# A change to a kernel

A Trainium2 kernel in raw Bass. Each change is traced through the code before it is run; then its result is given, and at the end why.

## The inputs

The reference program's inputs, by name, type and shape:

~~~text
L0_attn_x: float32 [4, 1024, 256]
L0_attn_w_attn: float32 [768, 256]
L0_attn_w_proj: float32 [256, 256]
L0_ffn_gate_w: float32 [8, 256]
L0_ffn_gate_b: float32 [8]
L0_ffn_expert_bias: float32 [8]
L0_ffn_w1: float32 [8, 256, 1024]
L0_ffn_b1: float32 [8, 1024]
L0_ffn_w2: float32 [8, 1024, 256]
L0_ffn_b2: float32 [8, 256]
~~~

## The kernel

This version passes the check below. Parts that the changes do not touch are left out, as marked.

~~~python
from contextlib import ExitStack
import concourse.bass as bass
from concourse import mybir
F32 = mybir.dt.float32
F16 = mybir.dt.float16
BF16 = mybir.dt.bfloat16
I32 = mybir.dt.int32
ALU = mybir.AluOpType
ACT = mybir.ActivationFunctionType
X_AX = mybir.AxisListType.X
B, T, D = 4, 1024, 256
NT = B * T
NC = NT // 128
CPB = T // 128
H = 16
E = 8
F = 1024
NS = NT // 128 + E - 1
XSH = 10
R = 8
LAG = 12
NR = 8
NW = 8 * E
EXP = 255 << 23
C_ID, C_MASK, C_ME, C_MH, C_ONE, C_WT, C_SL, C_T, C_N = (0, 128, 256, 258, 266, 274, 282, 321, 322)
D_RST, D_P, D_C32, D_N = (0, 256, 384, 416)
class Count:
    def __init__(self, sem):
        self.sem, self.n = sem, 0
    def up(self):
        self.n += 1
        return self.sem
def on(c):
    return 0 <= c < NC
def n_inter(c):
    return c - c // CPB
def n_state(c):
    return c + 1 - (c + 1) // CPB
def program(nc, x, wall, wp, gb, eb, w1, b1, w2, b2, cst, cst2, tri, out):
    ctx = ExitStack()
    with ctx:
        def sb(name, shape, dt):
            return ctx.enter_context(nc.sbuf_tensor(name, shape, dt))
        def sem(name):
            return ctx.enter_context(nc.semaphore(name))
        PS = [ctx.enter_context(nc.psum_tensor(f"ps{i}", [128, 512], F32)) for i in range(8)]
        W = sb("W", [128, E * 8192], F16)
        ST = sb("ST", [128, 4096], F32)
        CT = sb("CT", [128, C_N], F32)
        XR = [sb(f"XR{i}", [128, 512], F32) for i in range(R)]
        xT = [sb(f"xT{i}", [128, 512], F16) for i in range(2)]
        WA = sb("WA", [128, 2, 2, 776], F16)
        AR = sb("AR", [128, 8960], F32)
        L = sb("L", [128, NC, E], F32)
        GBE = sb("GBE", [128, 2, E], F32)
# ... lines 56 to 60 left out
        DN = sb("DN", [128, 16], F32)
# ... lines 62 to 67 left out
        MX = sb("MX", [128, E, 2], F32)
        MM = sb("MM", [1, E, 2], F32)
        BM = sb("BM", [128, E], F32)
        BMD = sb("BMD", [8, 9], F32)
        EM = sb("EM", [128, E, 2], F32)
        EB = sb("EB", [128, E], F32)
        EH = sb("EH", [128, E], I32)
        SC = sb("SC", [128, E, 2], I32)
        SB = sb("SB", [128, E], I32)
        TAs = sb("TAs", [128, E, 2], I32)
        ni = sb("ni", [128, 4], I32)
        SI = sb("SI", [128, 4], I32)
        SV = sb("SV", [128, 4], I32)
        def ar(a, n, dt=F32):
            v = AR[:, a:a + n]
            return v if dt == F32 else v.bitcast(dt)
        def cc(a, n, p=128):
            return CT[0:p, a:a + n]
        def sv(i):
            return SV[:, i:i + 1].bitcast(F32)
        QK = [ar(512 * i, 512) for i in range(2)]
        HL = [ar(1024 + 512 * i, 512, F16).rearrange("p (s n) -> p s n", s=2) for i in range(2)]
        KM = [ar(2048 + 512 * i, 512, F16).rearrange("p (o s n) -> p o s n", o=2, s=2) for i in range(2)]
        S32 = [ar(3072 + 512 * i, 512) for i in range(4)]
        KT32 = [ar(5120 + 256 * i, 256) for i in range(2)]
        YT1 = ar(5632, 512)
        Y32 = ar(6144, 256)
        YT2 = ar(6400, 256)
        XN = ar(6656, 256)
        V32 = [ar(6912 + 512 * i, 512).rearrange("p (h e) -> p h e", h=16) for i in range(2)]
        T32 = ar(7936, 512).rearrange("p (g h e) -> p g h e", g=2, h=8)
        WPF = ar(8448, 512).rearrange("p (k n) -> p k n", k=2)
        X16 = [t[:, 0:256].bitcast(F16) for t in XR]
        WF = ar(0, 1552).rearrange("p (k n) -> p k n", k=2)
        SQ = ar(1552, 1552).rearrange("p (k n) -> p k n", k=2)
        ONF = ar(3200, 128)
        TRI = ar(3328, 128)
        ID32 = cc(C_ID, 128)
        PMX = PS[7][0:1, 256:512].rearrange("p (i n) -> p i n", i=2)
        PMA = PS[7][:, 0:2]
        PBX = PS[2][0:8, 0:128]
        PBA = PS[2][:, 128:136]
        PX = PS[7][:, 0:256].bitcast(F16)
        msk = cc(C_MASK, 128).rearrange("p (o n) -> p o n", o=1).broadcast_to((128, 4, 128))
        mh = cc(C_MH, 8).rearrange("p (o h z) -> p o h z", o=1, z=1).broadcast_to((128, 2, 8, 17))
        VA = ST[:, 0:2048]
        VX = ST[:, 2048:4096]
        R1 = VA[:, 0:256].rearrange("p (c e) -> p c e", e=E)
        R2 = VA[:, 256:512].rearrange("p (c e) -> p c e", e=E)
        O32 = VA[:, 512:768].rearrange("p (c e) -> p c e", e=E)
        TT = VA[:, 768:1024].rearrange("p (e c) -> p e c", e=E)
        PI = VA[:, 1024:1280].rearrange("p (e c) -> p e c", e=E)
        M1 = VA[:, 1280:1312]
        M2 = VA[:, 1312:1344]
        POS = VA[:, 1344:1376]
        POSI = VA[:, 1376:1408].bitcast(I32)
        SLI = VA[:, 1408:1440].bitcast(I32)
        PLI = VA[:, 1440:1472].bitcast(I32)
        NSI = VA[:, 1472:1480].bitcast(I32)
        NSF = VA[:, 1480:1488]
        CSF = VA[:, 1488:1496]
        BAS = VA[:, 1496:1504]
        O16 = VA[:, 1504:1632].bitcast(BF16)
        LC = VA[:, 1632:2048]
        GE = VX[:, 0:NS * 8].rearrange("p (s e) -> p s e", e=8)
        ESF = VX[:, 320:320 + NS]
        IDF = VX[:, 384:384 + NS]
        EQS = VX[:, 512:512 + 32 * NS // 2].bitcast(BF16).rearrange("p (c s) -> p c s", c=32)
        AO = ar(1536, 2048).bitcast(BF16).rearrange("p (c n) -> p c n", c=32)
        BO = ar(3584, 1248).bitcast(BF16)[:, 0:32 * 2 * NS].rearrange("p (c s) -> p c s", c=32)
        wt = cc(C_WT, 8).rearrange("p (o e) -> p o e", o=1).broadcast_to((128, NC, E))
        NG = 4
        XG = [ar(i * 512, 512) for i in range(NG)]
        B2 = ar(2048, 2048)
        OUT = [ar(4096 + i * 256, 256) for i in range(3)]
        RB = [ar(4864 + i * 256, 256) for i in range(3)]
        es, es8, ids = (ar(6656 + i * NS, NS, I32) for i in range(3))
        XT16 = [ar(6144 + i * 256, 256, F16) for i in range(2)]
        H32 = [ST[:, i * 512:(i + 1) * 512] for i in range(2)]
        HH = [ST[:, 2048 + i * 256:2304 + i * 256].bitcast(F16) for i in range(4)]
        HL2 = [ST[:, 3072 + i * 256:3328 + i * 256].bitcast(F16) for i in range(4)]
        PT = PS[6][:, 0:256].bitcast(F16)
        scr = nc.dram_tensor("scr", [NT, 512], F32, kind="Internal").ap()
        outr = out.rearrange("b t d -> (b t) d")
        xr = x.rearrange("b t d -> (b t) d")
        def bc(ap, n):
            return ap.rearrange("p (c o) -> p c o", o=1).broadcast_to((128, ap.shape[1], n))
        def bm(ap, n):
            return ap.rearrange("p (o c) -> p o c", o=1).broadcast_to((128, n, ap.shape[1]))
        def quarter(n):
            return (w1, w2)[n % 8 // 4][n // 8][:, n % 4 * 512:n % 4 * 512 + 512]
        def staged(n, half):
            o = half * 2048 + n % 4 * 512
            return ST[:, o:o + 512]
        def weights(n):
            ex, i, q = n // 8, n % 8 // 4, n % 4
            src = staged(n, 1)
            if i == 0:
                o = ex * 8192 + q * 512
                return src, W[:, o:o + 512], W[:, o + 2048:o + 2560]
            o = ex * 8192 + 4096 + q * 1024
            w = W[:, o:o + 1024].rearrange("p (f l n) -> p f l n", f=2, l=2)
            return src.rearrange("p (f n) -> p f n", f=2), w[:, :, 0], w[:, :, 1]
        def experts(engine, tile, unit, s):
            n = min(NR, NS - s)
            _, v = nc.values_load_multi_w_load_instructions(
                tile[0:1, s:s + n], engines=(engine,), min_val=0, max_val=(E - 1) * unit,
                skip_runtime_bounds_check_because="a slot's expert is a sum of E - 1 comparisons, each 0 or 1")
            return {s + i: v[i] for i in range(n)}
        d_x = [sem(f"d_x{i}") for i in range(R)]
        d_scr = [sem(f"d_scr{i}") for i in range(R)]
        d_wall, d_wp, d_cst, d_tri, d_small, d_cst2, d_b2 = (
            sem(n) for n in ("d_wall", "d_wp", "d_cst", "d_tri", "d_small", "d_cst2", "d_b2"))
        d_wm = [sem(f"d_wm{i}") for i in range(4)]
        d_ws = [sem(f"d_ws{i}") for i in range(4)]
        d_gat = [sem(f"d_gat{i}") for i in range(NG)]
        d_sca = [sem(f"d_sca{i}") for i in range(3)]
        p_ones, p_id, p_one16, p_tri, p_v32 = (sem(n) for n in ("p_ones", "p_id", "p_one16", "p_tri", "p_v32"))
        t_bmx, v_bmd, t_bma, v_eb1 = (sem(n) for n in ("t_bmx", "v_bmd", "t_bma", "v_eb1"))
        v_sq, t_sq, v_sv, a_wa, v_wa, v_bm = (sem(n) for n in ("v_sq", "t_sq", "v_sv", "a_wa", "v_wa", "v_bm"))
        names = ("na", "nn", "nb", "xh", "xl", "xt", "xTc", "qk", "relu", "exp", "phi", "hi", "lo", "km", "ktr", "kt",
                 "vg", "vh", "lg", "in", "st", "t32", "y1", "yt1", "y", "yt2", "y2", "pr", "res")
        S = {n: sem(f"s_{n}") for n in names}
        s_ = [sem(f"s_s{i}") for i in range(4)]
        sc_, pv_ = ([sem(f"s_{n}{i}") for i in range(2)] for n in ("sc", "pv"))
        v_wmx, a_wsc, a_whi, p_wlo = (sem(n) for n in ("v_wmx", "a_wsc", "a_whi", "p_wlo"))
        v_mx, t_mx, v_mm, t_mxa, v_sc, v_ffn = (sem(n) for n in ("v_mx", "t_mx", "v_mm", "t_mxa", "v_sc", "v_ffn"))
        v_o16, t_cnt, v_es, v_bo, t_ids, v_ids, v_xg0 = (
            sem(n) for n in ("v_o16", "t_cnt", "v_es", "v_bo", "t_ids", "v_ids", "v_xg0"))
        v_rb, t_tx, a_tx, v_out, t_g2 = (sem(f"f_{n}") for n in ("rb", "ptx", "tx", "out", "g2"))
        t_g1, v_h, a_hh, v_hl, t_hd = (sem(f"f_{n}") for n in ("g1", "h", "hh", "hl", "hd"))
        dv, po = Count(sem("dv")), Count(sem("po"))
        def sync(e):
            def load_x(c):
                if c >= R:
                    e.wait_ge(d_scr[c % R], 16 * (c // R))
                e.dma_start(XR[c % R][:, 256:512], xr[c * 128:(c + 1) * 128, :]).then_inc(d_x[c % R], 16)
            def load_max(n):
                if n >= 4:
                    e.wait_ge(v_wmx, n - 3)
                e.dma_start(staged(n, 0), quarter(n)).then_inc(d_wm[n % 4], 16)
            def load_split(n):
                if n >= 4:
                    e.wait_ge(p_wlo, n - 3)
                e.dma_start(staged(n, 1), quarter(n)).then_inc(d_ws[n % 4], 16)
            e.dma_start(WF, wall).then_inc(d_wall, 16)
            load_x(0)
            e.dma_start(CT[:, :], cst).then_inc(d_cst, 16)
            load_x(1)
            e.dma_start(TRI, tri).then_inc(d_tri, 16)
            e.dma_start(GBE[:, 0, :], gb).then_inc(d_small, 16)
            e.dma_start(GBE[:, 1, :], eb).then_inc(d_small, 16)
            e.dma_start(B1[:, :, :], b1).then_inc(d_small, 16)
            for n in range(4):
                load_max(n)
            for c in range(2, 4):
                load_x(c)
            e.dma_start(WPF, wp).then_inc(d_wp, 16)
            for c in range(4, R):
                load_x(c)
            for n in range(4):
                load_split(n)
            for p in range(NC + 5):
                if on(p - 5) and p - 5 + R < NC:
                    load_x(p - 5 + R)
                for n in (2 * p + 2, 2 * p + 3):
                    if 4 <= n < NW:
                        load_max(n)
                for n in (2 * p - 8, 2 * p - 7):
                    if 4 <= n < NW:
                        load_split(n)
                c = p - 4
                if on(c):
                    e.wait_ge(S["res"], c + 1)
                    e.dma_start(scr[c * 128:(c + 1) * 128, :], XR[c % R][:, :]).then_inc(d_scr[c % R], 16)
            e.wait_ge(p_wlo, NW)
            e.dma_start(LC, cst2).then_inc(d_cst2, 16)
            e.wait_ge(v_ids, 1)
            e.dma_start(B2, b2).then_inc(d_b2, 16)
        def tensor(e):
            e.wait_ge(p_ones, 1)
            e.wait_ge(v_sq, 1)
            for n0, n1, bank in ((0, 512, 0), (512, 776, 1)):
                for k in range(2):
                    a = e.matmul(PS[bank][:, 0:n1 - n0], ONF, SQ[:, k, n0:n1], start=(k == 0), stop=(k == 1))
            a.then_inc(t_sq, 1)
            def xt(c):
                e.wait_ge(S["xl"], c + 1)
                if c == 0:
                    e.wait_ge(p_id, 1)
                if c >= 1:
                    e.wait_ge(S["xTc"], c)
                if c // 4 >= 1:
                    e.wait_ge(v_sc, 3 * (c // 4) - 2)
                for i in range(4):
                    a = e.transpose(PX[:, i * 128:(i + 1) * 128], X16[c % R][:, i * 128:(i + 1) * 128], id16[:, :])
                a.then_inc(S["xt"], 1)
            def x_part(c, l, k):
                return xT[c % 2][:, l * 256 + k * 128:l * 256 + (k + 1) * 128]
            def qk(c):
                e.wait_ge(S["xTc"], c + 1)
                if c == 0:
                    e.wait_ge(v_wa, 1)
                if c >= 1:
                    e.wait_ge(S["kt"], c)
                for j in range(4):
                    n = 0
                    for k in range(2):
                        for xl_, wl in ((0, 0), (1, 0), (0, 1)):
                            n += 1
                            a = e.matmul(PS[0][:, j * 128:(j + 1) * 128], WA[:, wl, k, j * 128:(j + 1) * 128],
                                         x_part(c, xl_, k), start=(n == 1), stop=(n == 6))
                a.then_inc(S["qk"], 1)
            def vg(c):
                if c >= 1:
                    e.wait_ge(S["lg"], c)
                    e.wait_ge(S["vh"], c)
                n = 0
                for k in range(2):
                    for xl_, wl in ((0, 0), (0, 1), (1, 0)):
                        n += 1
                        a = e.matmul(PS[1][:, 0:264], x_part(c, xl_, k), WA[:, wl, k, 512:776],
                                     start=(n == 1), stop=(n == 6))
                a.then_inc(S["vg"], 1)
            def ktr(c):
                e.wait_ge(S["phi"], c + 1)
                for g in range(2):
                    a = e.transpose(PS[0][:, g * 128:(g + 1) * 128], QK[c % 2][:, 256 + g * 128:384 + g * 128], ID32)
                a.then_inc(S["ktr"], 1)
            def scores(c, i):
                e.wait_ge(S["km"], c + 1)
                if i == 0:
                    if c >= 1:
                        e.wait_ge(s_[2], c)
                        e.wait_ge(s_[3], c)
                else:
                    e.wait_ge(s_[0], c + 1)
                    e.wait_ge(s_[1], c + 1)
                for b in range(4):
                    g, o = b // 2, b % 2
                    for n, (kl, ql) in enumerate(((0, 0), (0, 1), (1, 0))):
                        for t in range(2):
                            r0 = 32 * (2 * i + t)
                            a = e.matmul(PS[3 + t][:, b * 128:(b + 1) * 128],
                                         KM[c % 2][r0:r0 + 32, o, kl, g * 128:(g + 1) * 128],
                                         HL[c % 2][r0:r0 + 32, ql, g * 128:(g + 1) * 128],
                                         start=(n == 0), stop=(n == 2))
                a.then_inc(sc_[i], 1)
            def inter(c):
                if c % CPB == 0:
                    return
                e.wait_ge(S["t32"], n_state(c - 1))
                for g in range(2):
                    for i in range(2):
                        j = 2 * g + i
                        a = e.matmul(PS[5][:, j * 128:(j + 1) * 128], T32[:, g, 4 * i:4 * i + 4, :],
                                     QK[c % 2][:, g * 128:(g + 1) * 128], start=False, stop=True,
                                     skip_group_check=True)
                a.then_inc(S["in"], 1)
            def pv(c, i):
                e.wait_ge(s_[2 * i], c + 1)
                e.wait_ge(s_[2 * i + 1], c + 1)
                if i == 0:
                    e.wait_ge(S["vh"], c + 1)
                    if c >= 1:
                        e.wait_ge(S["y1"], c)
                for g in range(2):
                    for t in range(2):
                        for o in range(2):
                            j, b = 2 * g + i, 2 * t + o
                            a = e.matmul(PS[5][32 * b:32 * b + 32, j * 128:(j + 1) * 128],
                                         V32[c % 2][:, 8 * g + 4 * i + b, :],
                                         S32[2 * i + t][:, (2 * g + o) * 128:(2 * g + o + 1) * 128],
                                         start=(j == 0), stop=True, skip_group_check=True)
                a.then_inc(pv_[i], 1)
            def st(c):
                if c % CPB == CPB - 1:
                    return
                e.wait_ge(S["kt"], c + 1)
                e.wait_ge(S["vh"], c + 1)
                if n_state(c) > 1:
                    e.wait_ge(S["t32"], n_state(c) - 1)
                for g in range(2):
                    a = e.matmul(PS[6][:, g * 136:(g + 1) * 136], KT32[c % 2][:, g * 128:(g + 1) * 128],
                                 V32[c % 2][:, 8 * g:8 * g + 8, 0:17], start=(c % CPB == 0 and g == 0),
                                 stop=True, skip_group_check=True)
                a.then_inc(S["st"], 1)
            def yt1(c):
                e.wait_ge(S["y1"], c + 1)
                if c == 0:
                    e.wait_ge(v_eb1, 1)
                if c >= 1:
                    e.wait_ge(S["res"], c)
                for j in range(4):
                    a = e.transpose(PS[2][:, j * 128:(j + 1) * 128], YT1[:, j * 128:(j + 1) * 128], ID32)
                a.then_inc(S["yt1"], 1)
            def yt2(c):
                e.wait_ge(S["y"], c + 1)
                for k in range(2):
                    a = e.transpose(PS[2][:, k * 128:(k + 1) * 128], Y32[:, k * 128:(k + 1) * 128], ID32)
                a.then_inc(S["yt2"], 1)
            def pr(c):
                e.wait_ge(S["y2"], c + 1)
                if c == 0:
                    e.wait_ge(d_wp, 16)
                for k in range(2):
                    a = e.matmul(PS[2][:, 256:512], YT2[:, k * 128:(k + 1) * 128], WPF[:, k, :],
                                 start=(k == 0), stop=(k == 1))
                a.then_inc(S["pr"], 1)
            def mx(p):
                if p % 4 or not 1 <= p // 4 <= E:
                    return
                ex = p // 4 - 1
                e.wait_ge(v_mx, ex + 1)
                e.wait_ge(S["xTc"], min(p, NC))
                for i in range(2):
                    a = e.transpose(PMX[:, i, :], MX[:, ex, i:i + 1], ID32)
                a.then_inc(t_mx, 1)
            def mxa(p):
                if p % 4 or not 1 <= p // 4 <= E:
                    return
                ex = p // 4 - 1
                e.wait_ge(v_mm, ex + 1)
                e.matmul(PMA, cc(C_MASK, 128, 1), MM[:, ex, :], start=True, stop=True).then_inc(t_mxa, 1)
            for p in range(NC + 5):
                if on(p - 3):
                    scores(p - 3, 0)
                if on(p - 4):
                    yt1(p - 4)
                if on(p - 1):
# ... lines 398 to 428 left out
            e.wait_ge(v_bo, 1)
            for c in range(NC):
                a = e.matmul(PS[1][:, 0:2 * NS], AO[:, c, :], BO[:, c, :], start=(c == 0), stop=(c == NC - 1))
            a.then_inc(t_ids, 1)
            def tx(s):
                e.wait_ge(d_gat[s % NG], 16 * (s // NG + 1))
                if s >= 1:
                    e.wait_ge(a_tx, s)
                x16 = XG[s % NG][:, 0:256].bitcast(F16)
                for i in range(4):
                    a = e.transpose(PT[:, i * 128:(i + 1) * 128], x16[:, i * 128:(i + 1) * 128], id16[:, :])
                a.then_inc(t_tx, 1)
            at = {}
            def expert(s):
                if s % NR == 0:
                    at.update(experts(mybir.EngineType.PE, es8, 8192, s))
# ... lines 445 to 461 left out
            def g2(s, f):
                h, fs = 2 * s + f // 4, slice(f % 4 * 128, f % 4 * 128 + 128)
                if f % 4 == 0:
                    e.wait_ge(v_hl, h + 1)
                if f == 0 and s >= 2:
                    e.wait_ge(v_out, s - 1)
                off = 4096 + f * 512
                for src, w in ((HH, 512), (HL2, 256)):
                    a = e.matmul(PS[4 + s % 2][:, 0:w], src[h % 4][:, fs], W[:, off:off + 57344 + w][:, bass.ds(at[s], w)],
                                 start=(f == 0 and w == 512), stop=(f == 7), skip_group_check=True)
                if f == 3:
                    a.then_inc(t_hd, 1)
# ... lines 474 to 478 left out
            for t in range(8 * NS + LAG):
                s, f = t // 8, t % 8
                if s < NS:
                    g1(s, f)
                    if f == 2 and s + 1 < NS:
                        tx(s + 1)
                    if f == 4 and s + 1 < NS:
                        expert(s + 1)
                if t >= LAG:
                    g2((t - LAG) // 8, (t - LAG) % 8)
        def vector(e):
# ... lines 490 to 517 left out
            def largest_b1():
                e.wait_ge(t_bmx, 1)
                e.tensor_reduce(BMD[:, 8:9], PBX, X_AX, ALU.max).then_inc(dv.up(), 1)
                e.wait_ge(dv.sem, dv.n)
                e.tensor_scalar(BMD[:, 0:8], cc(C_ID, 8, 8), BMD[:, 8:9], None, ALU.mult).then_inc(v_bmd, 1)
            def exponent_b1():
                e.wait_ge(t_bma, 1)
                e.tensor_scalar(EB[:, :], PBA, 2.0 ** -47, 2.0 ** 113, ALU.max, ALU.min).then_inc(v_eb1, 1)
                e.wait_ge(v_eb1, 1)
                e.tensor_scalar(EB[:, :].bitcast(I32), EB[:, :].bitcast(I32), EXP, None,
                                ALU.bitwise_and).then_inc(dv.up(), 1)
                e.wait_ge(dv.sem, dv.n)
                e.tensor_scalar(EB[:, :].bitcast(I32), EB[:, :].bitcast(I32), float(1 << 23), None,
                                ALU.add).then_inc(dv.up(), 1)
                e.wait_ge(dv.sem, dv.n)
            def na(c):
                xb, m, r_ = XR[c % R], mv[:, c % 4, :], rsn[:, c // 2 % 2, :, c % 2:c % 2 + 1]
                e.wait_ge(d_x[c % R], 16 * (c // R + 1))
                e.bn_stats(st6[:, :], xb[:, 256:512]).then_inc(dv.up(), 1)
# ... lines 537 to 548 left out
            def nb(c):
                e.wait_ge(S["nn"], c // 2 + 1)
                if c >= 1:
                    e.wait_ge(S["xl"], c)
                e.tensor_scalar(XN, XR[c % R][:, 256:512], mv[:, c % 4, 0:1],
                                rsn[:, c // 2 % 2, 0, c % 2:c % 2 + 1],
                                ALU.subtract, ALU.mult).then_inc(S["nb"], 1)
            def phi(c):
                e.wait_ge(S["exp"], c + 1)
                e.scalar_tensor_tensor(QK[c % 2], PS[0][:, :], 1.0, QK[c % 2], ALU.min, ALU.add).then_inc(S["phi"], 1)
            def lo(c):
                e.wait_ge(S["hi"], c + 1)
                if c >= 2:
                    e.wait_ge(S["km"], c - 1)
                e.scalar_tensor_tensor(HL[c % 2][:, 1, :], QK[c % 2], sv(2), HL[c % 2][:, 0, :],
                                       ALU.mult, ALU.subtract).then_inc(S["lo"], 1)
            def s_mask(c, r):
                e.wait_ge(sc_[r // 2], c + 1)
                if c >= 1:
                    e.wait_ge(pv_[r // 2], c)
                e.scalar_tensor_tensor(S32[r].rearrange("p (b n) -> p b n", b=4),
                                       PS[3 + r % 2][:, :].rearrange("p (b n) -> p b n", b=4),
                                       sv(1), msk, ALU.mult, ALU.mult).then_inc(s_[r], 1)
            def t32(c):
                if c % CPB == CPB - 1:
                    return
                e.wait_ge(S["st"], n_state(c))
                if n_inter(c) > 0:
                    e.wait_ge(S["in"], n_inter(c))
                e.tensor_tensor(T32[:, :, :, 0:17], PS[6][:, 0:272].rearrange("p (g h e) -> p g h e", g=2, h=8),
                                mh, ALU.mult).then_inc(S["t32"], 1)
            def y(c):
                o = PS[2][:, :].rearrange("p (h e) -> p h e", h=16)
                d = DN[:, :].rearrange("p (h o) -> p h o", o=1)
                e.wait_ge(S["yt1"], c + 1)
                e.tensor_scalar(d, o[:, :, 16:17], 1e-6, None, ALU.add).then_inc(dv.up(), 1)
                e.wait_ge(dv.sem, dv.n)
                e.reciprocal(DN[:, :], DN[:, :]).then_inc(dv.up(), 1)
                e.wait_ge(dv.sem, dv.n)
                if c >= 1:
                    e.wait_ge(S["yt2"], c)
                e.tensor_tensor(Y32.rearrange("p (h e) -> p h e", h=16), o[:, :, 0:16],
                                d.broadcast_to((128, 16, 16)), ALU.mult).then_inc(S["y"], 1)
            def res(c):
                xb = XR[c % R]
                e.wait_ge(S["pr"], c + 1)
                e.tensor_tensor(xb[:, 256:512], PS[2][:, 256:512], xb[:, 256:512], ALU.add).then_inc(S["res"], 1)
            def w_max(n):
                if n >= NW:
                    return
                ex = n // 8
                e.wait_ge(d_wm[n % 4], 16 * (n // 4 + 1))
                e.tensor_reduce(MX8[:, n % 8 // 4, n % 4:n % 4 + 1], staged(n, 0), X_AX, ALU.max,
                                apply_absolute_value=True).then_inc(v_wmx, 1)
                if n % 8 == 7:
                    e.wait_ge(v_wmx, n + 1)
                    e.tensor_reduce(MX[:, ex, :], MX8[:, :, :], X_AX, ALU.max).then_inc(v_mx, 1)
            def largest(p):
                if p % 4 or not 1 <= p // 4 <= E:
                    return
                e.wait_ge(t_mx, p // 4)
                e.tensor_reduce(MM[:, p // 4 - 1, :], PMX, X_AX, ALU.max).then_inc(v_mm, 1)
            def scale(p):
                if p % 4 or not 1 <= p // 4 <= E:
                    return
                ex = p // 4 - 1
                m = EM[:, ex, :]
                e.wait_ge(t_mxa, ex + 1)
                e.tensor_scalar(m, PMA, 2.0 ** -47, 2.0 ** 113, ALU.max, ALU.min).then_inc(v_sc, 1)
                e.wait_ge(v_sc, 3 * ex + 1)
                e.tensor_scalar(m.bitcast(I32), m.bitcast(I32), EXP, None, ALU.bitwise_and).then_inc(v_sc, 1)
                e.wait_ge(v_sc, 3 * ex + 2)
                e.tensor_scalar(SC[:, ex, :], m.bitcast(I32), -1.0, 268.0 * 2 ** 23,
                                ALU.mult, ALU.add).then_inc(v_sc, 1)
# ... lines 623 to 638 left out
            na(1)
            for p in range(NC + 6):
                if on(p - 5):
                    res(p - 5)
                if on(p - 2):
                    phi(p - 2)
# ... lines 645 to 668 left out
                if p == 4 * E + 1:
                    scales_ffn()
            e.wait_ge(S["lg"], NC)
            e.wait_ge(p_wlo, 8 * E)
            e.tensor_tensor(R2, L[:, :, :], bm(GBE[:, 0, :], NC), ALU.add).then_inc(dv.up(), 1)
            e.wait_ge(dv.sem, dv.n)
            e.tensor_tensor(R1, R2, bm(GBE[:, 1, :], NC), ALU.add).then_inc(dv.up(), 1)
            e.wait_ge(dv.sem, dv.n)
            e.tensor_reduce(M1, R1, X_AX, ALU.max).then_inc(dv.up(), 1)
# ... lines 678 to 688 left out
            e.tensor_copy(TT, PS[0][:, 256:512].rearrange("p (c e) -> p e c", e=E)).then_inc(dv.up(), 1)
            e.wait_ge(dv.sem, dv.n)
            e.wait_ge(d_cst2, 16)
            e.tensor_tensor_scan(VA[:, 1024:1280], LC[:, D_RST:D_RST + 256], VA[:, 768:1024], 0.0,
                                 ALU.mult, ALU.add).then_inc(dv.up(), 1)
            e.wait_ge(dv.sem, dv.n)
            e.tensor_scalar(NSI, PI[:, :, NC - 1], 127.0, None, ALU.add).then_inc(dv.up(), 1)
            e.wait_ge(dv.sem, dv.n)
            e.tensor_scalar(NSI, NSI, 7, None, ALU.logical_shift_right).then_inc(dv.up(), 1)
            e.wait_ge(dv.sem, dv.n)
            e.tensor_copy(NSF, NSI).then_inc(dv.up(), 1)
            e.wait_ge(dv.sem, dv.n)
            e.tensor_tensor_scan(CSF, cc(C_ONE, 8), NSF, 0.0, ALU.mult, ALU.add).then_inc(dv.up(), 1)
            e.wait_ge(dv.sem, dv.n)
            e.tensor_tensor(BAS, CSF, NSF, ALU.subtract).then_inc(dv.up(), 1)
            e.wait_ge(dv.sem, dv.n)
            e.tensor_scalar(BAS, BAS, 128.0, None, ALU.mult).then_inc(dv.up(), 1)
            e.tensor_tensor(GE, bc(cc(C_SL, NS), 8), bm(CSF, NS), ALU.is_ge).then_inc(dv.up(), 1)
            e.wait_ge(dv.sem, dv.n)
            e.tensor_reduce(ESF, GE[:, :, 0:7], X_AX, ALU.add).then_inc(dv.up(), 1)
            e.wait_ge(dv.sem, dv.n)
            e.tensor_copy(es[:, :], ESF)
            e.tensor_scalar(es8[:, :], ESF, 8192.0, None, ALU.mult).then_inc(v_es, 1)
            e.tensor_tensor(PI, PI, TT, ALU.subtract).then_inc(dv.up(), 1)
            e.wait_ge(dv.sem, dv.n)
            e.tensor_tensor(PI, PI, bc(BAS, NC), ALU.add).then_inc(dv.up(), 1)
            e.wait_ge(dv.sem, dv.n)
            e.tensor_tensor(R1, PS[0][:, 0:256].rearrange("p (c e) -> p c e", e=E),
                            VA[:, 1024:1280].rearrange("p (e c) -> p c e", e=E), ALU.add).then_inc(dv.up(), 1)
            e.wait_ge(dv.sem, dv.n)
            e.tensor_tensor(R1, R1, O32, ALU.mult).then_inc(dv.up(), 1)
            e.wait_ge(dv.sem, dv.n)
            e.tensor_reduce(POS, R1, X_AX, ALU.add).then_inc(dv.up(), 1)
            e.wait_ge(dv.sem, dv.n)
            e.tensor_copy(POSI, POS).then_inc(dv.up(), 1)
            e.wait_ge(dv.sem, dv.n)
            e.tensor_scalar(SLI, POSI, 7, None, ALU.logical_shift_right)
            e.tensor_scalar(PLI, POSI, 127, None, ALU.bitwise_and).then_inc(dv.up(), 1)
            e.wait_ge(dv.sem, dv.n)
            e.tensor_copy(M1, SLI).then_inc(dv.up(), 1)
            e.wait_ge(dv.sem, dv.n)
            e.tensor_copy(M2, PLI).then_inc(dv.up(), 1)
            e.wait_ge(dv.sem, dv.n)
            e.tensor_tensor(EQS, bm(cc(C_SL, NS), NC), bc(M1, NS), ALU.is_equal).then_inc(dv.up(), 1)
            e.tensor_tensor(AO, bm(LC[:, D_P:D_P + 128], NC), bc(M2, 128), ALU.is_equal)
            e.wait_ge(dv.sem, dv.n)
            e.tensor_scalar(BO[:, :, 0:NS], EQS, cc(C_T, 1), None, ALU.mult)
            e.tensor_tensor(BO[:, :, NS:2 * NS], EQS, bc(LC[:, D_C32:D_C32 + 32], NS), ALU.mult).then_inc(v_bo, 1)
            e.wait_ge(t_ids, 1)
            e.tensor_scalar(IDF, PS[1][:, NS:2 * NS], 128.0, 4096.0, ALU.mult, ALU.add).then_inc(dv.up(), 1)
            e.wait_ge(dv.sem, dv.n)
            e.tensor_tensor(IDF, IDF, PS[1][:, 0:NS], ALU.add).then_inc(dv.up(), 1)
            e.wait_ge(dv.sem, dv.n)
            e.tensor_copy(ids[:, :], IDF).then_inc(v_ids, 1)
            for c in range(NC - R, NC):
                e.wait_ge(d_scr[c % R], 16 * (c // R + 1))
            for i in range(NG):
                e.memset(XG[i], 0.0).then_inc(v_xg0, 1)
            at = {}
            def expert(s):
                if s % NR == 0:
                    at.update(experts(mybir.EngineType.DVE, es, 1, s))
            def bias(s, q):
                h = 2 * s + q
                if h == 0:
                    e.wait_ge(v_ffn, 1)
                e.wait_ge(t_g1, h + 1)
                if h >= 2:
                    e.wait_ge(v_hl, h - 1)
                b = B1S[:, bass.ds(at[s] * 8 + 4 * q, 4)].rearrange("p (f o) -> p f o", o=1).broadcast_to((128, 4, 128))
                e.scalar_tensor_tensor(H32[h % 2].rearrange("p (f n) -> p f n", f=4),
                                       PS[h % 4][:, :].rearrange("p (f n) -> p f n", f=4),
                                       TAs[:, :, 0][:, bass.ds(at[s], 1)].bitcast(F32), b,
                                       ALU.mult, ALU.add).then_inc(v_h, 1)
            def low(h):
                e.wait_ge(a_hh, h + 1)
                if h >= 4:
                    if h % 2:
                        e.wait_ge(t_g2, h // 2 - 1)
                    else:
                        e.wait_ge(t_hd, h // 2 - 1)
                e.scalar_tensor_tensor(HL2[h % 4], H32[h % 2], 0.0, HH[h % 4], ALU.max, ALU.subtract).then_inc(v_hl, 1)
            def rest(s):
                if s == 0:
                    e.wait_ge(d_b2, 16)
                e.wait_ge(d_gat[s % NG], 16 * (s // NG + 1))
                if s >= 3:
                    e.wait_ge(v_out, s - 2)
                e.tensor_tensor(RB[s % 3], XG[s % NG][:, 256:512], B2[:, bass.ds(at[s] * 256, 256)],
                                ALU.add).then_inc(v_rb, 1)
            def add_up(s):
                ta = TAs[:, :, 1][:, bass.ds(at[s], 1)].bitcast(F32)
                e.wait_ge(t_g2, s + 1)
                e.wait_ge(v_rb, s + 1)
                if s >= 3:
                    e.wait_ge(d_sca[s % 3], 16 * (s // 3))
                e.scalar_tensor_tensor(OUT[s % 3], PS[4 + s % 2][:, 0:256], ta, RB[s % 3],
                                       ALU.mult, ALU.add).then_inc(dv.up(), 1)
                e.wait_ge(dv.sem, dv.n)
                e.scalar_tensor_tensor(OUT[s % 3], PS[4 + s % 2][:, 256:512], ta, OUT[s % 3],
                                       ALU.mult, ALU.add).then_inc(v_out, 1)
            for s in range(NS + 2):
                if s < NS:
                    if s == 0:
                        e.wait_ge(v_es, 1)
                    expert(s)
                    bias(s, 0)
                if s >= 2:
                    add_up(s - 2)
                if s < NS:
                    low(2 * s)
                    bias(s, 1)
                    rest(s)
                    low(2 * s + 1)
        def scalar(e):
            e.wait_ge(v_sv, 1)
            e.activation(WA[:, 0, :, :], WF, ACT.Copy, scale=sv(0)).then_inc(a_wa, 1)
            def xh(c):
                e.wait_ge(S["nb"], c + 1)
                e.activation(X16[c % R][:, 0:256], XN, ACT.Copy).then_inc(S["xh"], 1)
            def xTc(c):
                e.wait_ge(S["xt"], c + 1)
                if c >= 2:
                    e.wait_ge(S["vg"], c - 1)
                e.activation(xT[c % 2][:, :], PX, ACT.Copy).then_inc(S["xTc"], 1)
            def relu(c):
                e.wait_ge(S["qk"], c + 1)
                if n_inter(c - 2) > 0:
                    e.wait_ge(S["in"], n_inter(c - 2))
                e.activation(QK[c % 2], PS[0][:, :], ACT.Relu, scale=sv(3)).then_inc(S["relu"], 1)
            def exp(c):
                e.wait_ge(S["relu"], c + 1)
                e.activation(PS[0][:, :], PS[0][:, :], ACT.Exp, scale=sv(3)).then_inc(S["exp"], 1)
            def hi(c):
                e.wait_ge(S["phi"], c + 1)
                if c >= 2:
                    e.wait_ge(sc_[1], c - 1)
                e.activation(HL[c % 2][:, 0, :], QK[c % 2], ACT.Copy, scale=sv(2)).then_inc(S["hi"], 1)
            def kt(c):
                e.wait_ge(S["ktr"], c + 1)
                if n_state(c - 2) > 0:
                    e.wait_ge(S["st"], n_state(c - 2))
                e.activation(KT32[c % 2], PS[0][:, 0:256], ACT.Copy).then_inc(S["kt"], 1)
            def vh(c):
                e.wait_ge(S["vg"], c + 1)
                if c == 0:
                    e.wait_ge(p_v32, 1)
                if c >= 2:
                    e.wait_ge(pv_[1], c - 1)
                e.activation(V32[c % 2][:, :, 0:16], PS[1][:, 0:256].rearrange("p (h e) -> p h e", h=16), ACT.Copy,
                             scale=sv(3)).then_inc(S["vh"], 1)
            def lg(c):
                e.activation(L[:, c, :], PS[1][:, 256:264], ACT.Copy, scale=sv(3)).then_inc(S["lg"], 1)
            def y1(c):
                e.wait_ge(pv_[1], c + 1)
                if c % CPB:
                    e.wait_ge(S["in"], n_inter(c))
                if c >= 1:
                    e.wait_ge(S["yt1"], c)
                e.activation(YT1, PS[5][:, :], ACT.Copy).then_inc(S["y1"], 1)
            def y2(c):
                e.wait_ge(S["yt2"], c + 1)
                if c >= 1:
                    e.wait_ge(S["pr"], c)
                e.activation(YT2, PS[2][:, 0:256], ACT.Copy).then_inc(S["y2"], 1)
            def w_hi(n):
                if not 0 <= n < NW:
                    return
                src, hi_, _ = weights(n)
                e.wait_ge(a_wsc, n + 1)
                e.activation(hi_, src, ACT.Copy).then_inc(a_whi, 1)
            def w_scale(n):
                if not 0 <= n < NW:
                    return
                src = staged(n, 1)
                e.wait_ge(v_sc, 3 * (n // 8 + 1))
                e.wait_ge(d_ws[n % 4], 16 * (n // 4 + 1))
                e.activation(src, src, ACT.Copy,
                             scale=SC[:, n // 8, n % 8 // 4:n % 8 // 4 + 1].bitcast(F32)).then_inc(a_wsc, 1)
            for p in range(NC + 5):
                if on(p - 4):
                    y1(p - 4)
                if on(p - 2):
                    vh(p - 2)
                    lg(p - 2)
                w_scale(2 * (p - 5))
                if on(p - 1):
                    xTc(p - 1)
                if on(p - 2):
                    hi(p - 2)
                w_hi(2 * (p - 5))
                w_scale(2 * (p - 5) + 1)
                if on(p - 2):
                    kt(p - 2)
                w_hi(2 * (p - 5) + 1)
                if on(p - 4):
                    y2(p - 4)
                if on(p):
                    xh(p)
                if on(p - 1):
                    relu(p - 1)
                    exp(p - 1)
            def tx(s):
                e.wait_ge(t_tx, s + 1)
                if s >= 2:
                    e.wait_ge(t_g1, 2 * (s - 2) + 2)
                e.activation(XT16[s % 2], PT, ACT.Copy).then_inc(a_tx, 1)
            def high(h):
                e.wait_ge(v_h, h + 1)
                if h >= 4:
                    if h % 2:
                        e.wait_ge(t_g2, h // 2 - 1)
                    else:
                        e.wait_ge(t_hd, h // 2 - 1)
                e.activation(HH[h % 4], H32[h % 2], ACT.Relu).then_inc(a_hh, 1)
            tx(0)
            for s in range(NS):
                if s + 1 < NS:
                    tx(s + 1)
                high(2 * s)
                high(2 * s + 1)
        def gpsimd(e):
            e.memset(ONF, 1.0).then_inc(p_ones, 1)
            e.wait_ge(d_cst, 16)
            e.tensor_copy(id16[:, :], cc(C_ID, 128)).then_inc(p_id, 1)
            def nn(c):
                r_ = rsn[:, c // 2 % 2, :, :]
                e.wait_ge(S["na"], c + 1)
                for k in range(3):
                    m = 1.0 if k < 2 else float(2 ** XSH)
                    e.tensor_tensor(nr[:, :], r_[:, 0], r_[:, 0], ALU.mult).then_inc(po.up(), 1)
                    e.wait_ge(po.sem, po.n)
                    e.tensor_tensor(nr[:, :], nr[:, :], r_[:, 1], ALU.mult).then_inc(po.up(), 1)
                    e.wait_ge(po.sem, po.n)
                    e.tensor_scalar(nr[:, :], nr[:, :], -0.5 * m, 1.5 * m, ALU.mult, ALU.add).then_inc(po.up(), 1)
                    e.wait_ge(po.sem, po.n)
                    a = e.tensor_tensor(r_[:, 0], r_[:, 0], nr[:, :], ALU.mult)
                    if k < 2:
                        a.then_inc(po.up(), 1)
                        e.wait_ge(po.sem, po.n)
                a.then_inc(S["nn"], 1)
            def xl(c):
                e.wait_ge(S["xh"], c + 1)
                x16 = X16[c % R]
                e.tensor_tensor(x16[:, 256:512], XN, x16[:, 0:256], ALU.subtract).then_inc(S["xl"], 1)
            def km(c):
                e.wait_ge(S["lo"], c + 1)
                if c >= 2:
                    e.wait_ge(sc_[1], c - 1)
                for o in range(2):
                    a = e.tensor_scalar(KM[c % 2][:, o], HL[c % 2][:, :, 256:512], cc(C_ME + o, 1), None, ALU.mult)
                a.then_inc(S["km"], 1)
            def w_lo(n):
                if not 0 <= n < NW:
                    return
                src, hi, lo_ = weights(n)
                e.wait_ge(a_whi, n + 1)
                e.tensor_tensor(lo_, src, hi, ALU.subtract).then_inc(p_wlo, 1)
            for p in range(NC + 5):
                if on(p) and p % 2 == 0:
                    nn(p + 1)
                if p == 1:
                    for v in V32:
                        e.memset(v[:, :, 16:17], 1.0)
                        e.memset(v[:, :, 17:32], 0.0)
                    e.memset(T32[:, :, :, :], 0.0).then_inc(p_v32, 1)
                    e.memset(one16[:, :], 1.0).then_inc(p_one16, 1)
                    e.wait_ge(d_tri, 16)
                    e.tensor_copy(tri16[:, :], TRI).then_inc(p_tri, 1)
                w_lo(2 * (p - 5))
                if on(p - 2):
                    km(p - 2)
                if on(p):
                    xl(p)
                w_lo(2 * (p - 5) + 1)
            def gather(s):
                if s == 0:
                    e.wait_ge(v_ids, 1)
                if s < NG:
                    e.wait_ge(v_xg0, s + 1)
                else:
                    e.wait_ge(v_rb, s - NG + 1)
                    e.wait_ge(t_tx, s - NG + 1)
                e.indirect_dma_start(XG[s % NG], None, scr, bass.IndirectOffsetOnAxis(ids[:, s:s + 1], 0),
                                     bounds_check=NT - 1, oob_is_err=False).then_inc(d_gat[s % NG], 16)
            def scatter(s):
                e.wait_ge(v_out, s + 1)
                e.indirect_dma_start(outr, bass.IndirectOffsetOnAxis(ids[:, s:s + 1], 0), OUT[s % 3], None,
                                     bounds_check=NT - 1, oob_is_err=False).then_inc(d_sca[s % 3], 16)
            for s in range(NG):
                gather(s)
            for s in range(NS):
                if s + NG < NS:
                    gather(s + NG)
                scatter(s)
            for i in range(3):
                e.wait_ge(d_sca[i], 16 * ((NS - 1 - i) // 3 + 1))
        block = ctx.enter_context(nc.Block())
        block.tensor(tensor)
        block.vector(vector)
        block.scalar(scalar)
        block.gpsimd(gpsimd)
        block.sync(sync)
def kernel(**inputs):
    import numpy as np
    import concourse.bacc as _bacc
    from concourse import mybir as _mybir
    from concourse.bass_utils import run_bass_kernel_spmd as _run
    p = "L0_ffn_"
    x = np.ascontiguousarray(inputs["L0_attn_x"])
    wall = np.concatenate([inputs["L0_attn_w_attn"], inputs[p + "gate_w"]], 0)
    wall = np.ascontiguousarray(wall.T.reshape(2, 128, 776).transpose(1, 0, 2))
# ... lines 1001 to 1026 left out
    for name, a in (("x", x), ("wall", wall), ("wp", wp), ("gb", gb), ("eb", eb), ("w1", w1), ("b1", b1),
                    ("w2", w2), ("b2", b2), ("cst", cst), ("cst2", cst2), ("tri", tri)):
        arrays[f"in_{name}"] = a
        args.append(nc.dram_tensor(f"in_{name}", a.shape, _mybir.dt.from_np(a.dtype), kind="ExternalInput").ap())
    args.append(nc.dram_tensor("out_0", (B, T, D), _mybir.dt.float32, kind="ExternalOutput").ap())
# ... lines 1032 to 1035 left out
~~~

## The check

Each version is built for the chip and then run in the instruction-level simulator with its race detector on. The run must end, and the outputs must be finite and agree with the reference within bounds. A version can fail by a data race, a semaphore race, a deadlock, NaN or inf, wrong values, a read of memory that it has not written, or a refusal by the build. The simulator fills memory that was never written with NaN and refuses most reads of bytes that still belong to an earlier tile.

## Change 1, to the kernel above

~~~diff
--- before.py
+++ after.py
@@ -228,18 +228,20 @@
             for n in range(4):
                 load_split(n)
             for p in range(NC + 5):
-                if on(p - 5) and p - 5 + R < NC:
-                    load_x(p - 5 + R)
+                c = p - 5
+                if on(c):
+                    e.wait_ge(S["res"], c + 1)
+                    e.dma_start(scr[c * 128:(c + 1) * 128, :], XR[c % R][:, :]).then_inc(d_scr[c % R], 16)
                 for n in (2 * p + 2, 2 * p + 3):
                     if 4 <= n < NW:
                         load_max(n)
                 for n in (2 * p - 8, 2 * p - 7):
                     if 4 <= n < NW:
                         load_split(n)
-                c = p - 4
-                if on(c):
-                    e.wait_ge(S["res"], c + 1)
-                    e.dma_start(scr[c * 128:(c + 1) * 128, :], XR[c % R][:, :]).then_inc(d_scr[c % R], 16)
+                if on(c) and c + R < NC:
+                    load_x(c + R)
+            e.wait_ge(S["res"], NC)
+            e.dma_start(scr[(NC - 1) * 128:NC * 128, :], XR[(NC - 1) % R][:, :]).then_inc(d_scr[(NC - 1) % R], 16)
             e.wait_ge(p_wlo, NW)
             e.dma_start(LC, cst2).then_inc(d_cst2, 16)
             e.wait_ge(v_ids, 1)
@@ -841,8 +843,6 @@
                 e.activation(L[:, c, :], PS[1][:, 256:264], ACT.Copy, scale=sv(3)).then_inc(S["lg"], 1)
             def y1(c):
                 e.wait_ge(pv_[1], c + 1)
-                if c % CPB:
-                    e.wait_ge(S["in"], n_inter(c))
                 if c >= 1:
                     e.wait_ge(S["yt1"], c)
                 e.activation(YT1, PS[5][:, :], ACT.Copy).then_inc(S["y1"], 1)
~~~

### Trace

1. Diff. Sync loop: the `scr` store moves from c = p-4 to c = p-5 and to the top of the body. `load_x(c + R)` moves behind `load_max` and `load_split`. After the loop a store of chunk NC-1 is added. These touch `XR`, `scr`, `d_scr`, `d_x`, and `S["res"]`. Scalar `y1`: the wait on `S["in"]` goes, ahead of the read of `PS[5]`.

2. Constants: NT = 4096, NC = 32, R = 8. The loop is `for p in range(NC + 5)`, so p = 0..36. Old store index p-4: p = 4 gives 0, p = 35 gives 31, and p = 36 gives 32, which `on` rejects. Each chunk was stored once.

3. New store index p-5: p = 5 gives c = 0, p = 20 gives c = 15, p = 36 gives c = 31. `on(31)` is true, so the loop already stores all 32 chunks, the last under `e.wait_ge(S["res"], 32)`.

4. Does the added tail store repeat chunk 31? Its destination is `scr[(NC - 1) * 128:NC * 128, :]`, rows 3968..4095, its source `XR[31 % 8]` = XR[7], its semaphore d_scr[7]. The p = 36 store has the same three. Between them at p = 36: `load_max` would need n = 74 or 75 and `load_split` n = 64 or 65, all outside NW = 64, and `load_x(39)` is excluded. The only wait is `S["res"]` >= 32, already met. Nothing waits on d_scr[7] between the two stores.

5. Are the two writes ordered by the shared Sync queue? The Trainium skill's DMA page says that two DMAs through one engine or queue are not ordered in their writes, and that the completion semaphore is the available ordering. Here both write the same 128 rows of 512 fp32 with no such wait. That is an unordered write after write in DRAM, although the bytes are equal.

6. Semaphore d_scr[7]: stores of chunks 7, 15, 23, 31 bring it to 16, 32, 48, 64; the extra one brings it to 80. Vector's final wait is `16 * (31 // 8 + 1)` = 64. With two stores in flight, sixteen units above 48 may mix both DMAs' increments. The wait can therefore pass before either has fully landed. The gather then reads `scr` after `v_xg0`, and nothing waits for 80. This is a second consequence and comes later in the program.

7. Ordinary slot reuse after the move: c = 0 at p = 5 stores XR[0], then `load_x(8)` waits d_scr[0] >= 16 before overwriting columns 256:512. c = 15 stores XR[7] and then `load_x(23)` waits d_scr[7] >= 32. c = 23 is followed by `load_x(31)` with a wait for 48. That source reuse is closed by the `load_x` wait.

8. Can the later `load_x` starve the pipeline? At p = 5, `load_max(12)` needs v_wmx >= 9 and `load_max(13)` needs >= 10; no split load runs before n = 4, at p = 6, which needs p_wlo >= 1, given by GpSimd at p = 5. At p = 20, split n = 32 and 33 need p_wlo >= 29 and 30; `w_lo(28)` and `w_lo(29)` run at GpSimd p = 19. In the old order these waits also preceded the next phase's `load_x`. The store at p = 20 waits res(15), which Vector issues at its p = 20. The Vector body's `w_max` and `na` calls are partly left out, but no cycle appears in the printed lines.

9. Does `y1` still cover inter(c)? PS[5] receives `pv` (`start=(j == 0)`, i = 0 only) and `inter` (`start=False`). `inter` has no wait on `y1`, so it relies on queue position after pv(c, 0). If it stands before pv(c, 1), `pv_[1]` covers it, since matmuls complete in program order. If it stands after, ScalarE reads the bank while TensorE writes it. The calls lie in the omitted lines 398 to 428, so this remains undecided and carries no weight.

10. Operands: the tail store has the same shapes as the loop store and is legal. No allocation changes. The `scales_ffn` body is omitted and not altered.

11. Ranking: the duplicate write is met first, at Sync's issue of the tail DMA directly behind the p = 36 store. It happens on every schedule. Vector's wait for 64 on d_scr[7] comes after `v_ids`, later. The values would probably agree, since both stores carry equal bytes. The forecast is a data race on `scr` rows 3968..4095, with a semaphore race on d_scr[7] as the nearest alternative.

Verdict before the run: it fails with a data race (chance of passing: 4 in 100).

### Result

The version failed with a data race.

~~~text
RaceCondition: Single-core race (core 0)
WRITE(scr) without proper synchronization with prior op WRITE(scr) that updates d_scr7 to 64, but this WRITE only waited on d_scr7 >= 48. Both are SDMA packets (numbered per (queue, engine) ring, over the whole run, in the order their producers registered them): prior is packets on HWDGE queue of SP (qSPDynamicHW) engines 0,1,2,3,4,5,6,7,8,9,10,11,12,13,14,15 (#198 on engine 0); current is packets on HWDGE queue of SP (qSPDynamicHW) engines 0,1,2,3,4,5,6,7,8,9,10,11,12,13,14,15 (#199 on engine 0): same ring (engine 0), but no packet from #198 up to (not including) #199 carries DMB or WB, and a [cut]
Prior Instruction I-23656 :  SP DMACopy wait:S[s_res]>=32 out=[dt.float32@scr_set+2031616:[[512, 128], [1, 512]]] in=[dt.float32@XR7_set:[[512, 128], [1, 512]]] queue=qSPDynamicHW mode=Copy oob_is_err=True cce_op=AluOpType.bypass single_packet=False ant_dge_precooked=True  update:S[d_scr7]+=16
Current Instruction I-23658 :  SP DMACopy wait:S[s_res]>=32 out=[dt.float32@scr_set+2031616:[[512, 128], [1, 512]]] in=[dt.float32@XR7_set:[[512, 128], [1, 512]]] queue=qSPDynamicHW mode=Copy oob_is_err=True cce_op=AluOpType.bypass single_packet=False ant_dge_precooked=True  update:S[d_scr7]+=16
~~~

## Trying a fix

Steps 3 to 5 found it: #198 and #199 both write chunk 31's rows of scr (offset 2031616) from XR7 after s_res >= 32. The loop already stores chunk NC - 1, so the repair removes the surplus tail store; that also settles step 6's count of 64.

~~~diff
--- before.py
+++ after.py
@@ -241,6 +241,4 @@
                 if on(c) and c + R < NC:
                     load_x(c + R)
-            e.wait_ge(S["res"], NC)
-            e.dma_start(scr[(NC - 1) * 128:NC * 128, :], XR[(NC - 1) % R][:, :]).then_inc(d_scr[(NC - 1) % R], 16)
             e.wait_ge(p_wlo, NW)
             e.dma_start(LC, cst2).then_inc(d_cst2, 16)
~~~

The loop's p = 36 store becomes the only write of chunk 31. Four stores then bring d_scr[7] to exactly 64, the count Vector waits for before the gathers. The moved stores and loads keep their waits, and the failing run reached the tail store, so they did not deadlock earlier. The remaining risk is y1 without its wait on S["in"]: its safety likely rests on inter preceding pv(c, 1) in left-out lines. Chance of passing: 88 in 100.

The patched version passed the check.

The pass confirms that the loop's p = 36 store suffices and that d_scr[7] ends at the 64 Vector waits for; the patched version was not run on a chip. The patch cures the fault by removing the second write. Only the surplus tail store is given up; the moved stores and loads stay. The forecast's order of `inter` and `pv(c, 1)` is a guess at left-out lines, and no run tested the `y1` hunk alone.

## Why change 1 failed

The rule comes from the message and from the Trainium skill's DMA page: two DMAs on one queue are not ordered in their writes; the completion semaphore orders them. Before the change each chunk was stored once, and the next store from the same slot came behind the `d_scr` wait in `load_x`.

On a chip, the two overlapping writes carry equal bytes from XR[7]. But the duplicate also increments d_scr[7], so a count of 64 on that semaphore alone no longer shows that the rows have landed. The skill page reports stale reads for two DMAs in flight on one semaphore; for this kernel it is not run.

The trace in hindsight. The forecast was right, and steps 3 to 5 decided it. The extra increment of step 6 follows from the code: it is ordered neither after Vector's wait nor after the increments that the wait counts. The message does not report it, and the patched version lacks it. Step 6's claim that the wait can pass before the rows have landed leaves out Vector's earlier `e.wait_ge(d_cst2, 16)`. Sync issues that load behind both stores, and by the same DMA page an engine's increment lands only after that engine's earlier writes. If the load runs on all 16 engines, as its 128 partitions suggest (the shape of `cst2` is in left-out lines), the rows have landed on a chip before Vector reaches the wait for 64.

Step 9 rested on left-out lines and stayed open. The patched version also drops the `S["in"]` wait in `y1`, so in the simulator that removal raised nothing there. Step 8, partly on unseen Vector lines, is settled by the same pass: the moved `load_x` does not deadlock.

To carry over. When a DMA store is shifted to a later loop phase and a tail copy is added, evaluate the index at the last trip: if the loop already reaches the last chunk, the tail writes the same DRAM rows again with no completion wait between, and adds increments to a semaphore that others count.
